# A change to a kernel

A Trainium2 kernel in Tile for eight cores. Each change is traced through the code before it is run; then its result is given, and at the end why.

## The inputs

From the reference program:

~~~python
kernel_name = 'mk_xattn_seq_d1_seqx_r4_2f29ba'
~~~

The reference program's inputs, by name, type and shape, before any split over the cores:

~~~text
x: bfloat16 [8, 256, 512]
ctx_2048: bfloat16 [8, 256, 512]
L0_xattn_ln1_w: bfloat16 [512]
L0_xattn_ln1_b: bfloat16 [512]
L0_xattn_ln2_w: bfloat16 [512]
L0_xattn_ln2_b: bfloat16 [512]
L0_xattn_maa_x: bfloat16 [512]
L0_xattn_maa_w1: bfloat16 [512, 160]
L0_xattn_maa_w2: bfloat16 [5, 32, 512]
L0_xattn_maa_stack: bfloat16 [5, 512]
L0_xattn_time_decay: bfloat16 [512]
L0_xattn_decay_w1: bfloat16 [512, 64]
L0_xattn_decay_w2: bfloat16 [64, 512]
L0_xattn_faaaa: bfloat16 [32, 16]
L0_xattn_Wr: bfloat16 [512, 512]
L0_xattn_Wk: bfloat16 [512, 512]
L0_xattn_Wv: bfloat16 [512, 512]
L0_xattn_Wg: bfloat16 [512, 512]
L0_xattn_Wo: bfloat16 [512, 512]
L0_xattn_gn_w: bfloat16 [512]
L0_xattn_gn_b: bfloat16 [512]
L0_xattn_ffn_maa_k: bfloat16 [512]
L0_xattn_ffn_maa_r: bfloat16 [512]
L0_xattn_ffn_Wk: bfloat16 [512, 512]
L0_xattn_ffn_Wr: bfloat16 [512, 512]
L0_xattn_ffn_Wv: bfloat16 [512, 512]
~~~

## The kernel

This version passes the check below.

~~~python
import concourse.bass as bass
from concourse import mybir
from concourse.libnrt import CoreAddress, get_dma_mask_from_physical, logical_to_physical_core_id
ACT = mybir.ActivationFunctionType
ALU = mybir.AluOpType
ET = mybir.EngineType
BF = mybir.dt.bfloat16
F32 = mybir.dt.float32
PRE = "L0_xattn_"
EPS = 1e-5
NWARM = 8
PIECES = ((0, 0, 256), (0, 256, 512), (1, 0, 256), (1, 256, 512))
def input_shard_spec():
    return {
        "x": (("core_a", "core_b", "hbm"), None, None),
        "ctx_2048": (("core_a", "core_b", "hbm"), None, None),
    }
def kernel(tc, ins, outs):
    nc = tc.nc
    g = {k[len(PRE):]: v for k, v in ins.items() if k.startswith(PRE)}
    x_d, ctx_d, out = ins["x"], ins["ctx_2048"], outs[0]
    V, S, G, T, Y = nc.vector, nc.scalar, nc.gpsimd, nc.tensor, nc.sync
    with (
        tc.sbuf_pool(name="sb", bufs=1) as sb,
        tc.psum_pool(name="pa", bufs=2) as pa,
        tc.psum_pool(name="pt", bufs=4) as pt,
    ):
        def tile(shape, dt, name, **kw):
            return sb.tile(shape, dt, name=name, **kw)
        def big(name):
            return pa.tile([128, 1024], F32, name=name, tag="A")
        def bank(name, shape=(128, 512), dt=F32):
            return pt.tile(list(shape), dt, name=name, tag="T")
        fl = lambda t: t[:].rearrange("p h j t -> p (h j t)")
        q128 = lambda ap: ap.rearrange("(a p) -> a p", p=128)
        def hj(name, dt=BF):
            return tile([128, 2, 4, 128], dt, name)
        def jh(ap):
            return ap.rearrange("p (j h t) -> p h j t", j=4, h=2)
        with tc.manual_schedule(engines={ET.PE, ET.Activation, ET.DVE, ET.Pool, ET.SP}):
            eps = tile([128, 1], F32, "eps")
            dum = tile([128, 1], F32, "dum")
            V.memset(eps[:], EPS)
            S.activation(dum[:], eps[:], ACT.Abs_reciprocal_sqrt)
            x_sb = tile([128, 2, 512], BF, "x_sb")
            xv = x_d[0].rearrange("(h p) e -> p h e", h=2)
            rows1 = tile([40, 128], BF, "rows1")
            rows2 = tile([28, 128], BF, "rows2")
            for h in range(2):
                Y.dma_start(out=x_sb[:, h, :], in_=xv[:, h, :])
            Y.dma_start(out=rows1[0:4, :], in_=q128(g["ln1_w"][:]))
            Y.dma_start(out=rows1[4:8, :], in_=q128(g["ln1_b"][:]))
            Y.dma_start(out=rows1[8:16, :], in_=ctx_d[0, 0:2, :].rearrange("r (a p) -> (r a) p", p=128))
            Y.dma_start(out=rows1[16:20, :], in_=q128(g["maa_x"][:]))
            Y.dma_start(out=rows1[20:40, :], in_=g["maa_stack"][:, :].rearrange("i (a p) -> (i a) p", p=128))
            w1 = tile([128, 4, 160], BF, "w1")
            Y.dma_start(out=w1[:], in_=g["maa_w1"][:, :].rearrange("(a p) f -> p a f", p=128))
            wvn = tile([128, 4, 512], BF, "wvn")
            Y.dma_start(out=wvn[:], in_=g["Wv"][:, :].rearrange("(a p) f -> p a f", p=128))
            m2a = tile([128, 512], BF, "m2a")
            m2b = tile([96, 512], BF, "m2b")
            dw1 = tile([128, 4, 96], BF, "dw1")
            dw2 = tile([65, 512], BF, "dw2")
            Y.dma_start(out=m2a[:], in_=g["maa_w2"][0:4].rearrange("i k e -> (i k) e"))
            Y.dma_start(out=dw1[:, :, 0:64], in_=g["decay_w1"][:, :].rearrange("(a p) f -> p a f", p=128))
            Y.dma_start(out=dw2[0:64, :], in_=g["decay_w2"][:, :])
            Y.dma_start(out=dw2[64:65, :], in_=g["time_decay"][:].unsqueeze(0))
            WT = {}
            def load_t(n):
                WT[n] = tile([128, 4, 512], BF, "wt_" + n)
                Y.dma_start_transpose(out=WT[n][:], in_=g[n][:, :])
            load_t("Wk")
            load_t("Wr")
            s0 = tile([128, 4, 16], BF, "s0")
            Y.dma_start(out=m2b[64:96, :], in_=g["maa_w2"][4])
            Y.dma_start(out=s0[:], in_=ctx_d[0, 2:18, :].flatten().rearrange("(j p d) -> p j d", j=4, p=128))
            for n, nm in enumerate(["faaaa", "gn_w", "gn_b", "ln2_w", "ln2_b", "ffn_maa_k", "ffn_maa_r"]):
                src = g[nm][:, :].rearrange("(a h) k -> a (h k)", a=4) if nm == "faaaa" else q128(g[nm][:])
                Y.dma_start(out=rows2[4 * n:4 * n + 4, :], in_=src)
            load_t("Wo")
            load_t("Wg")
            load_t("ffn_Wk")
            load_t("ffn_Wr")
            load_t("ffn_Wv")
            ident = tile([128, 128], BF, "ident")
            b1 = tile([128, 128], BF, "b1")
            ones = tile([128, 512], BF, "ones")
            V.memset(ones[:], 1.0)
            G.memset(ident[:], 0.0)
            G.affine_select(out=ident[:], in_=ident[:], compare_op=ALU.not_equal, fill=1.0, base=0,
                            pattern=[[-1, 128]], channel_multiplier=1)
            def hot(ap, n):
                for _ in range(n):
                    T.matmul(ap, lhsT=ones[:, 0:128], rhs=ones[:], start=True, stop=True, skip_group_check=True)
            def warm(n, w=512):
                wu = bank("wu")
                for _ in range(n):
                    T.matmul(wu[:, 0:w], lhsT=ones[:, 0:128], rhs=ones[:, 0:w], start=True, stop=True, skip_group_check=True)
            warm(NWARM)
            G.memset(b1[:], 1.0)
            bv = b1[:].rearrange("p (h d) -> p h d", d=16)
            G.affine_select(out=bv, in_=bv, compare_op=ALU.is_ge, fill=0.0, base=0,
                            pattern=[[-16, 8], [0, 16]], channel_multiplier=1)
            G.affine_select(out=bv, in_=bv, compare_op=ALU.is_ge, fill=0.0, base=15,
                            pattern=[[16, 8], [0, 16]], channel_multiplier=-1)
            b16 = tile([128, 128], BF, "b16")
            V.tensor_scalar(b16[:], b1[:], 1.0 / 16, None, ALU.mult)
            cmat = tile([128, 128], BF, "cmat")
            V.tensor_tensor(cmat[:], ident[:], b16[:], ALU.subtract)
            m4 = tile([128, 4], F32, "m4")
            lm_ = tile([128, 1], F32, "lm_")
            m8 = tile([128, 8], F32, "m8")
            V.reduce_sum(m8[:], ident[:].rearrange("p (i c) -> p c i", c=8), axis=mybir.AxisListType.X)
            V.reduce_sum(lm_[:], ident[:, 0:64], axis=mybir.AxisListType.X)
            V.reduce_sum(m4[:], b1[:, 0:128:16].rearrange("p (a v) -> p v a", v=4), axis=mybir.AxisListType.X)
            drep = tile([128, 4, 16, 16], F32, "drep")
            kbe = tile([128, 2, 512], BF, "kbe")
            kbo = tile([128, 2, 512], BF, "kbo")
            dh = tile([65, 256], BF, "dh")
            G.memset(drep[:, :, :, 0:1], 0.0)
            G.memset(kbe[:], 0.0)
            G.memset(kbo[:], 0.0)
            G.memset(dh[64:65, :], 1.0)
            cols1 = tile([128, 40], F32, "cols1")
            ln1w, ln1b, st0, st1 = (lambda j: cols1[:, j:j + 1]), (lambda j: cols1[:, 4 + j:5 + j]), cols1[:, 8:12], cols1[:, 12:16]
            mxc = lambda j: cols1[:, 16 + j:17 + j]
            st_1 = tile([128, 2, 6], F32, "st_1")
            mv_1 = tile([128, 2, 2], F32, "mv_1")
            sd_1 = tile([128, 2], F32, "sd_1")
            z1 = tile([128, 2, 512], BF, "z1")
            lnt = [bank("lnt%d" % i_, (128, 2, 2, 128), BF) for i_ in range(2)]
            def norm_a(src, st, mv, sd, h):
                V.bn_stats(st[:, h, :], src)
                V.bn_aggr(mv[:, h, :], st[:, h, :])
                S.activation(sd[:, h:h + 1], mv[:, h, 1:2], ACT.Abs_reciprocal_sqrt, bias=eps[:, 0:1])
            def norm_b(src, mv, sd, z, h):
                V.tensor_scalar(z, src, mv[:, h, 0:1], sd[:, h:h + 1], ALU.subtract, ALU.mult)
            norm_a(x_sb[:, 0, :], st_1, mv_1, sd_1, 0)
            norm_a(x_sb[:, 1, :], st_1, mv_1, sd_1, 1)
            tp = bank("tp1")
            for h in range(2):
                norm_b(x_sb[:, h, :], mv_1, sd_1, z1[:, h, :], h)
                for j in range(4):
                    T.transpose(lnt[j // 2][:, j % 2, h, :], z1[:, h, 128 * j:128 * j + 128], ident[:])
                if h == 0:
                    T.matmul(tp[:, 0:40], lhsT=rows1[:], rhs=ident[0:40, 0:40], start=True, stop=True)
            V.tensor_copy(cols1[:], tp[:, 0:40])
            S.activation(dum[:], sd_1[:, 1:2], ACT.Tanh)
            ext1 = tile([128, 4, 2, 136], BF, "ext1")
            V.tensor_copy(ext1[:, :, 0, 0:1], st1.unsqueeze(2))
            w1s = tile([128, 4, 160], BF, "w1s")
            for j in (0, 2, 1, 3):
                dst = ext1[:, j, :, 8:136].rearrange("p h (i c) -> p h c i", c=8)
                src = lnt[j // 2][:, j % 2, :, :].rearrange("p h (c i) -> p h c i", c=8)
                if j < 2:
                    V.tensor_scalar(dst, src, ln1w(j), ln1b(j), ALU.mult, ALU.add)
                else:
                    S.activation(dst, src, ACT.Identity, bias=ln1b(j), scale=ln1w(j))
            for j in range(2):
                G.tensor_scalar(w1s[:, j, :], w1[:, j, :], mxc(j), None, ALU.mult)
            G.tensor_copy(dw1[:, :, 64:96], w1[:, :, 128:160])
            for j in range(2, 4):
                S.activation(w1s[:, j, :], w1[:, j, :], ACT.Copy, scale=mxc(j))
            V.tensor_copy(ext1[:, :, 0, 1:8], ext1[:, :, 0, 128:135])
            V.tensor_copy(ext1[:, :, 1, 0:1], ext1[:, :, 0, 135:136])
            V.tensor_copy(ext1[:, :, 1, 1:8], ext1[:, :, 1, 128:135])
            xn = ext1[:, :, :, 8:136]
            sx = tile([128, 4, 2, 128], BF, "sx")
            V.tensor_tensor(sx[:], ext1[:, :, :, 0:128], xn, ALU.subtract)
            xnn = tile([128, 4, 257], BF, "xnn")
            sxn = tile([128, 4, 256], BF, "sxn")
            G.tensor_copy(xnn[:, :, 0:1], st1.unsqueeze(2))
            for h in range(2):
                G.tensor_copy(xnn[:, :, 1 + 128 * h:129 + 128 * h].rearrange("p j (c i) -> p j i c", c=8), xn[:, :, h, :].rearrange("p j (i c) -> p j i c", c=8))
            pxa = bank("pxa")
            pxr = lambda t, mm: t[0:mm, 0:256].rearrange("p (h t) -> p h t", h=2)
            def pre_lora(ps, c0, mm, part):
                for j in range(4):
                    T.matmul(pxr(ps, mm), lhsT=(w1s if part else w1)[:, j, c0:c0 + mm], rhs=(sx if part else xn)[:, j], start=(not part and j == 0), stop=(part == 1 and j == 3))
            wvc = tile([128, 4, 512], BF, "wvc")
            wps = []
            def wv_centre(es):
                ps = big("wvc01") if len(es) == 2 else bank("wvc%d" % es[0])
                for i_, e in enumerate(es):
                    for a in range(4):
                        T.matmul(ps[:, 512 * i_ + 128 * a:512 * i_ + 128 * a + 128], lhsT=wvn[:, a, 128 * e:128 * e + 128], rhs=cmat[:], start=True, stop=True)
                wps.append(ps)
            pre_lora(pxa, 0, 128, 0)
            wv_centre((0, 1))
            pre_lora(pxa, 0, 128, 1)
            wv_centre((2,))
            wv_centre((3,))
            V.tensor_copy(wvc[:, 0:2, :].rearrange("p a f -> p (a f)"), wps[0][:])
            xxa = tile([128, 256], BF, "xxa")
            xxb = tile([96, 256], BF, "xxb")
            S.activation(xxa[:], pxa[:, 0:256], ACT.Tanh)
            S.activation(wvc[:, 2, :], wps[1][:], ACT.Copy)
            V.tensor_copy(wvc[:, 3, :], wps[2][:])
            def lora_mm(o, i, j):
                lo = 32 * i if i < 4 else 64
                mw, xx = (m2a, xxa) if i < 4 else (m2b, xxb)
                T.matmul(o, lhsT=mw[lo:lo + 32, 128 * j:128 * j + 128], rhs=xx[lo:lo + 32, :], start=True, stop=True, tile_position=(lo, 0))
            stk = lambda i, j: cols1[:, 20 + 4 * i + j:21 + 4 * i + j]
            def lora(i, nm):
                ps = big("lora" + nm)
                for j in range(4):
                    lora_mm(ps[:, 256 * j:256 * j + 256], i, j)
                return lambda j: ps[:, 256 * j:256 * j + 256]
            def lora_t(i, nm, mid=None):
                ps = []
                for j2 in range(2):
                    ps.append(bank("lora%s%d" % (nm, j2)))
                    for j in range(2):
                        lora_mm(ps[j2][:, 256 * j:256 * j + 256], i, 2 * j2 + j)
                    if mid and j2 == 0:
                        mid()
                return lambda j: ps[j // 2][:, 256 * (j % 2):256 * (j % 2) + 256]
            def mix(ps, i, nm):
                lm = tile([128, 4, 2, 128], BF, "lm" + nm)
                for j in range(4):
                    V.scalar_tensor_tensor(lm[:, j].rearrange("p h t -> p (h t)"), ps(j), stk(i, j),
                                           sx[:, j].rearrange("p h t -> p (h t)"), ALU.add, ALU.mult)
                return lm
            def mix_s(ps, i, nm):
                lm = tile([128, 4, 2, 128], BF, "lm" + nm)
                for j in range(4):
                    S.activation(lm[:, j].rearrange("p h t -> p (h t)"), ps(j), ACT.Identity, bias=stk(i, j))
                V.tensor_tensor(lm[:], lm[:], sx[:], ALU.mult)
                return lm
            def mix_add(lm):
                V.tensor_tensor(lm[:], lm[:], xn, ALU.add)
            def proj(ps, src, w, js=range(4)):
                for j in js:
                    for e in range(4):
                        T.matmul(ps[:, 256 * j:256 * j + 256], lhsT=w[:, e, 128 * j:128 * j + 128], rhs=src(e), start=(e == 0), stop=(e == 3))
            of_ = lambda t: (lambda e: t[:, e, :, :])
            lw = lora(1, "w")
            lmw = mix(lw, 1, "w")
            lk = lora(0, "k")
            lmk = mix_s(lk, 0, "k")
            pd = bank("pd", (96, 256))
            for e in range(4):
                T.matmul(pd[:], lhsT=dw1[:, e, :], rhs=xn[:, e], start=(e == 0), stop=(e == 3))
            for e in range(4):
                T.matmul(pd[64:96, :], lhsT=w1s[:, e, 128:160], rhs=sx[:, e], start=False, stop=(e == 3), tile_position=(0, 64), skip_group_check=True)
            G.tensor_tensor(sxn[:], xnn[:, :, 0:256], xnn[:, :, 1:257], ALU.subtract)
            mix_add(lmk)
            for e in range(4):
                T.matmul(pd[0:64, :], lhsT=dw1[:, e, 0:64], rhs=lmw[:, e, :, :], start=False, stop=(e == 3), skip_group_check=True)
            S.activation(dh[0:64, :], pd[0:64, :], ACT.Tanh)
            S.activation(xxb[64:96, :].rearrange("p (h c i) -> p h i c", h=2, c=8), pd[64:96, :].rearrange("p (h i c) -> p h i c", h=2, c=8), ACT.Tanh)
            lv_ = lora(2, "v")
            lmg = tile([128, 4, 256], BF, "lmg", tag="z1")
            e1 = hj("e1", F32)
            kt, wt = hj("kt"), hj("wt")
            for j2 in range(2):
                pw = bank("pww%d" % j2)
                for j in range(2):
                    jj = 2 * j2 + j
                    T.matmul(pw[:, 256 * j:256 * j + 256], lhsT=dw2[:, 128 * jj:128 * jj + 128], rhs=dh[:], start=True, stop=True)
                S.activation(e1[:, :, 2 * j2:2 * j2 + 2, :], pw[:].rearrange("p (j h t) -> p h j t", j=2, h=2), ACT.Exp)
            pk = big("pk")
            proj(pk, of_(lmk), WT["Wk"], (0, 1))
            lrt = lora_t(3, "r")
            proj(pk, of_(lmk), WT["Wk"], (2, 3))
            lmv = mix(lv_, 2, "v")
            mix_add(lmv)
            S.activation(fl(wt), fl(e1), ACT.Exp, scale=-1.0)
            ts = tile([128, 960], F32, "ts")
            wl = tile([128, 896], BF, "wl")
            src, off, n = fl(e1), 0, 512
            for _ in range(4):
                pv = src.rearrange("p (m s c) -> p m s c", s=2, c=8)
                dst = ts[:, off:off + n]
                G.tensor_tensor(dst.rearrange("p (m c) -> p m c", c=8), pv[:, :, 0, :], pv[:, :, 1, :], ALU.add)
                src, off, n = dst, off + n, n // 2
            S.activation(wl[:, 0:512], ts[:, 0:512], ACT.Exp, scale=-1.0)
            S.activation(kt[:], jh(pk[:]), ACT.Copy)
            S.activation(wl[:, 512:896], ts[:, 512:896], ACT.Exp, scale=-1.0)
            lmr = mix(lrt, 3, "r")
            tp = bank("tp2")
            T.matmul(tp[:, 0:28], lhsT=rows2[:, :], rhs=ident[0:28, 0:28], start=True, stop=True)
            cols2 = tile([128, 28], F32, "cols2")
            V.tensor_copy(cols2[:], tp[:, 0:28])
            s0m = tile([128, 4], F32, "s0m")
            s0c = tile([128, 4, 16], BF, "s0c")
            V.reduce_sum(s0m[:], s0[:], axis=mybir.AxisListType.X)
            V.scalar_tensor_tensor(s0c[:], s0m[:].unsqueeze(2).to_broadcast([128, 4, 16]), -1.0 / 16, s0[:], ALU.mult, ALU.add)
            uc = lambda j: cols2[:, j:j + 1]
            ln2w, ln2b = (lambda j: cols2[:, 12 + j:13 + j]), (lambda j: cols2[:, 16 + j:17 + j])
            mkc = lambda j: cols2[:, 20 + j:21 + j]
            G.tensor_tensor(lmr[:], lmr[:], xn, ALU.add)
            gnh = tile([128, 8], F32, "gnh")
            ublk = tile([128, 4, 128], BF, "ublk")
            G.tensor_copy(gnh[:], cols2[:, 4:12])
            for j in range(4):
                G.tensor_scalar(ublk[:, j, :], b1[:], uc(j), None, ALU.mult)
            w2, w4, w8 = wl[:, 0:512], wl[:, 512:768], wl[:, 768:896]
            t16 = ts[:, 896:960].rearrange("p (h j c) -> p h j c", h=2, j=4)
            pn = big("vn")
            for h in range(2):
                for e in range(4):
                    T.matmul(pn[:, 512 * h:512 * h + 512], lhsT=lmv[:, e, h], rhs=wvc[:, e, :], start=(e == 0), stop=(e == 3))
            lgt = lora_t(4, "g")
            vz = tile([128, 8, 2, 512], BF, "vz")
            vn = tile([128, 2, 512], BF, "vn")
            def lr(t, l, s):
                return fl(t).rearrange("p (m s i c) -> p m s i c", s=2, i=l, c=8)[:, :, s, :, :]
            def wb(w, l, s):
                return w.rearrange("p (m s c) -> p m s c", s=2, c=8)[:, :, s, :].unsqueeze(2).to_broadcast([128, 64 // l, l, 8])
            S.activation(vn[:].rearrange("p a f -> p (a f)"), pn[:], ACT.Copy)
            kb, rf, rf16 = hj("kb"), hj("rf"), hj("rf16")
            kb8 = tile([128, 2, 4, 128], BF, "kb8", tag="lmw")
            f1 = lambda t, s: lr(t, 1, s).rearrange("p m i c -> p m (i c)")
            V.tensor_copy(f1(kb, 1), f1(kt, 1))
            V.tensor_tensor(f1(kb, 0), f1(kt, 0), f1(wt, 1), ALU.mult)
            V.tensor_tensor(lr(kb, 2, 0), lr(kb, 2, 0), wb(w2, 2, 1), ALU.mult)
            V.tensor_tensor(lr(kb, 4, 0), lr(kb, 4, 0), wb(w4, 4, 1), ALU.mult)
            def kb_transpose(lv, kb):
                tpk = bank("tpk%d" % lv, (128, 2, 512), BF)
                for h in range(2):
                    for j in range(4):
                        T.transpose(tpk[:, h, 128 * j:128 * j + 128], kb[:, h, j, :], ident[:])
                return tpk
            k8n = tile([128, 2, 512], BF, "k8n")
            tpk0 = kb_transpose(0, kb)
            V.tensor_tensor(lr(kb8, 8, 0), lr(kb, 8, 0), wb(w8, 8, 1), ALU.mult)
            V.tensor_copy(lr(kb8, 8, 1).rearrange("p m i c -> p m (i c)"), lr(kb, 8, 1).rearrange("p m i c -> p m (i c)"))
            tpk = kb_transpose(1, kb8)
            for j in range(4):
                S.activation(lmg[:, j, :], lgt(j), ACT.Identity, bias=stk(4, j))
            hv = lambda ap: ap.rearrange("p a (h s d) -> p (a h) s d", s=2, d=16)
            for s, dst in ((0, kbe), (1, kbo)):
                S.activation(hv(dst[:])[:, :, s, :], hv(tpk[:])[:, :, s, :], ACT.Copy)
            pr_ps = big("pr")
            proj(pr_ps, of_(lmr), WT["Wr"])
            for c in range(8):
                V.tensor_scalar(vz[:, c, :, :], vn[:], m8[:, c:c + 1], None, ALU.mult)
            pvt = bank("pvt", (128, 2, 4, 128), BF)
            for h in range(2):
                for j in range(4):
                    T.transpose(pvt[:, h, j, :], vn[:, h, 128 * j:128 * j + 128], ident[:])
            rt = hj("rt")
            S.activation(rt[:], jh(pr_ps[:]), ACT.Copy)
            for hh in range(2):
                S.activation(drep[:, :, :, 1 + 8 * hh:9 + 7 * hh], t16[:, hh, :, 0:8 - hh].unsqueeze(2).to_broadcast([128, 4, 16, 8 - hh]), ACT.Exp, scale=-1.0)
            vt = hj("vt")
            S.activation(k8n[:], tpk0[:], ACT.Copy, scale=lm_[:, 0:1])
            S.activation(vt[:], pvt[:], ACT.Copy)
            def r_decay():
                G.tensor_copy(f1(rf, 0), f1(rt, 0))
                G.tensor_tensor(f1(rf, 1), f1(rt, 1), f1(wt, 0), ALU.mult)
                G.tensor_tensor(lr(rf, 2, 1), lr(rf, 2, 1), wb(w2, 2, 0), ALU.mult)
                G.tensor_tensor(lr(rf, 4, 1), lr(rf, 4, 1), wb(w4, 4, 0), ALU.mult)
                G.tensor_tensor(lr(rf16, 8, 1), lr(rf, 8, 1), wb(w8, 8, 0), ALU.mult)
                sp2 = lambda t: t[:].rearrange("p h j (s t) -> p (h j) s t", s=2)[:, :, 0, :]
                G.tensor_copy(sp2(rf16), sp2(rf))
            v8 = lambda t: fl(t).rearrange("p (m n) -> p m n", n=64)
            chain = {1: v8(rt)}
            def band_a(d):
                n = 64 - 8 * d
                pr = tile([128, 16, n], BF, "pr%d" % d, tag="pr%d" % d)
                if d >= 2:
                    gd = tile([128, 16, 64], BF, "gd%d" % d, tag="gd%d" % (d % 3))
                    V.tensor_tensor(gd[:, :, 8 * d:64], chain[d - 1][:, :, 8 * d:64], v8(wt)[:, :, 8:64 - 8 * (d - 1)], ALU.mult)
                    chain[d] = gd[:]
                V.tensor_tensor(pr[:], (chain[d] if d else v8(rt))[:, :, 8 * d:64], v8(kt)[:, :, 0:n], ALU.mult)
                return pr
            def band_s(d, pr):
                n = 64 - 8 * d
                sbv = tile([128, 2, 8 * n], BF, "sbv%d" % d, tag="sbv%d" % d)
                if d >= 4:
                    ps = bank("sb%d" % d)
                    T.matmul(ps[:, 0:16 * n], lhsT=b1[:], rhs=pr[:], start=True, stop=True)
                    S.activation(sbv[:].rearrange("p b x -> p (b x)"), ps[:, 0:16 * n], ACT.Copy)
                    return sbv
                for b in range(2):
                    ps = bank("sb%d%d" % (d, b))
                    if d == 0:
                        for j in range(4):
                            T.matmul(ps[:, 128 * j:128 * j + 128], lhsT=ublk[:, j, :], rhs=pr[:, 8 * b + 2 * j:8 * b + 2 * j + 2, :], start=True, stop=True)
                    else:
                        T.matmul(ps[:, 0:8 * n], lhsT=b1[:], rhs=pr[:, 8 * b:8 * b + 8, :], start=True, stop=True)
                    S.activation(sbv[:, b, :], ps[:, 0:8 * n], ACT.Copy)
                return sbv
            def band_b(d, sbv, E=V):
                n = 64 - 8 * d
                md = tile([128, 16, n], BF, "md%d" % d, tag="md%d" % (d % 4))
                E.tensor_tensor(md[:], sbv[:].rearrange("p b (a n) -> p (b a) n", n=n), v8(vt)[:, :, 0:n], ALU.mult)
                for b in range(2):
                    T.matmul(OUT[b][:].rearrange("p j (h n) -> p (j h) n", h=2)[:, :, 8 * d:64],
                             lhsT=ident[:], rhs=md[:, 8 * b:8 * b + 8, :], start=(d == 0), stop=False, skip_group_check=True)
            def state16():
                ps = pa.tile([128, 4, 16, 16], F32, name="st16", tag="A")
                for j in range(4):
                    for h in range(2):
                        nn = 8 - h
                        for s, kbx in ((0, kbe), (1, kbo)):
                            for q in range(4):
                                ch = 128 * j + 32 * q
                                T.matmul(ps[32 * q:32 * q + 32, j, :, 1 + 8 * h:1 + 8 * h + nn].rearrange("p d c -> p c d"),
                                         lhsT=kbx[:, h, ch:ch + 32], rhs=vz[:, 0:nn, h, ch + 16 * s:ch + 16 * s + 16],
                                         start=(s == 0), stop=(s == 1), tile_position=(0, 32 * q), skip_group_check=True)
                for j in range(4):
                    T.matmul(ps[:, j, :, 0:1], lhsT=ident[:], rhs=s0c[:, j, :].unsqueeze(2), start=True, stop=True)
                return ps
            s8 = [tile([128, 8, 4, 4, 16], BF, "s8%d" % h) for h in range(2)]
            s16 = [tile([128, 8, 4, 4, 16], BF, "s16%d" % h) for h in range(2)]
            stc = tile([128, 4, 16, 16], BF, "stc", tag="x5")
            def state8(h, v2, ps=None):
                ps = ps or big("st8%d%d" % (h, v2))
                views = [ps[:, 512 * i_:512 * i_ + 512].rearrange("p (j c d) -> p j c d", j=4, d=16) for i_ in range(2)]
                for i_, pv in enumerate(views):
                    v = 2 * v2 + i_
                    for j in range(4):
                        for q in range(2):
                            ch = 128 * j + 64 * q
                            T.matmul(pv[64 * q:64 * q + 64, j, :, :], lhsT=k8n[:, h, ch:ch + 64],
                                     rhs=vz[:, :, h, ch + 16 * v:ch + 16 * v + 16], start=True, stop=True, tile_position=(0, 64 * q))
                def evac(es=(0, 1)):
                    for i_ in es:
                        pv = views[i_]
                        v = 2 * v2 + i_
                        S.activation(s8[h][:, :, :, v, :].rearrange("p c j d -> p j c d"), pv, ACT.Copy, scale=m4[:, v:v + 1])
                return evac
            w8_ = lambda h, c8, j: s8[h][:, c8, j].rearrange("p s d -> p (s d)")
            w16 = lambda h, c8, j: s16[h][:, c8, j].rearrange("p s d -> p (s d)")
            def inter(sw, rr_, lo, h, c8s):
                for c8 in c8s:
                    for j in range(4):
                        for q in range(2):
                            sl = slice(64 * q, 64 * q + 64)
                            T.matmul(OUT[h][sl, j, lo + c8:128:8], lhsT=sw(h, c8, j)[sl], rhs=rr_[sl, h, j, lo + c8:128:8],
                                     start=False, stop=(lo == 64 and c8 == 7), tile_position=(64 * q, 64 * q), skip_group_check=True)
            a, sv, OUT = {}, {}, []
            ps16 = state16()
            G.tensor_tensor(lmg[:], lmg[:], sxn[:], ALU.mult)
            G.tensor_tensor(lmg[:], lmg[:], xnn[:, :, 1:257], ALU.add)
            r_decay()
            a[0] = band_a(0)
            a[1] = band_a(1)
            sv[0] = band_s(0, a[0])
            state8(0, 0)()
            sv[1] = band_s(1, a[1])
            V.tensor_tensor_scan(stc[:].rearrange("p j d c -> p (j d c)"), drep[:].rearrange("p j d c -> p (j d c)"), ps16[:].rearrange("p j d c -> p (j d c)"), 0.0, ALU.mult, ALU.add)
            def s16_mask(h, p_):
                V.tensor_scalar(s16[h][:, :, :, p_, :].rearrange("p c j d -> p j d c"), stc[:, :, :, 8 * h:8 * h + 8], m4[:, p_:p_ + 1], None, ALU.mult)
            for p_ in range(4):
                s16_mask(0, p_)
            pg = big("pg")
            proj(pg, lambda e: lmg[:, e, :], WT["Wg"])
            OUT.extend(bank("OUT%d" % h, (128, 4, 128)) for h in range(2))
            gn = tile([128, 4, 2, 128], BF, "gn", tag="lmv")
            ev = state8(0, 1)
            S.activation(dum[:], sv[1][:, 0, 0:1], ACT.Silu)
            ev()
            band_b(0, sv[0])
            a[2] = band_a(2)
            sv[2] = band_s(2, a[2])
            S.activation(gn[:].rearrange("p j h t -> p (j h t)"), pg[:], ACT.Silu)
            band_b(1, sv[1])
            inter(w16, rf16, 0, 0, range(8))
            a[3] = band_a(3)
            sv[3] = band_s(3, a[3])
            S.activation(dum[:], gn[:, 0, 0, 0:1], ACT.Abs_reciprocal_sqrt, bias=eps[:, 0:1], scale=0.0)
            a[4] = band_a(4)
            sv[4] = band_s(4, a[4])
            band_b(2, sv[2])
            a[5] = band_a(5)
            sv[5] = band_s(5, a[5])
            ev0 = state8(1, 0)
            band_b(3, sv[3])
            gnb = [tile([128, 4, 128], BF, "gnb%d" % h) for h in range(2)]
            gnw = [tile([128, 4, 128], BF, "gnw%d" % h) for h in range(2)]
            for t, o in ((gnw, 0), (gnb, 4)):
                for h in range(2):
                    G.tensor_tensor(t[h][:], gn[:, :, h], gnh[:, o:o + 4].unsqueeze(2).to_broadcast([128, 4, 128]), ALU.mult)
            wkm = [tile([128, 4, 512], BF, "wkm%d" % i_, tag=("wvn", "wvc")[i_]) for i_ in range(2)]
            G.tensor_tensor(wkm[0][:], WT["ffn_Wk"][:], cols2[:, 20:24].unsqueeze(2).to_broadcast([128, 4, 512]), ALU.mult)
            G.tensor_tensor(wkm[1][:], WT["ffn_Wk"][:], wkm[0][:], ALU.subtract)
            for d in (6, 7):
                a[d] = band_a(d)
            pvb = big("pvb")
            for d in (4, 5, 6, 7):
                if d < 6:
                    inter(w8_, rf, 64, 0, (0, 1, 2, 3) if d == 4 else (4, 5, 6, 7))
                    sv[d + 2] = band_s(d + 2, a[d + 2])
            for d in (4, 5, 6, 7):
                band_b(d, sv[d])
            ev0((0,))
            for p_ in range(4):
                s16_mask(1, p_)
            px = [bank("px%d" % h_) for h_ in range(2)]
            def gn_b(h, es=range(4)):
                for e in es:
                    T.matmul(px[h][:], lhsT=gnb[h][:, e, :], rhs=WT["Wo"][:, e, :], start=False, stop=False)
            x1 = [tile([128, 512], BF, "x1%d" % h) for h in range(2)]
            st_2 = [tile([128, 1, 6], F32, "st_2%d" % h) for h in range(2)]
            mv_2 = [tile([128, 1, 2], F32, "mv_2%d" % h) for h in range(2)]
            sd_2 = [tile([128, 1], F32, "sd_2%d" % h) for h in range(2)]
            z2 = [tile([128, 512], BF, "z2%d" % h) for h in range(2)]
            ext2 = [tile([128, 4, 129], BF, "ext2%d" % h) for h in range(2)]
            V.tensor_copy(ext2[0][:, :, 0:1], st0.unsqueeze(2))
            sx2 = [tile([128, 4, 128], BF, "sx2%d" % h) for h in range(2)]
            yT = [tile([128, 4, 128], BF, "yT%d" % h) for h in range(2)]
            pv2 = {}
            sq = [tile([128, 512], BF, "sq%d" % h) for h in range(2)]
            sd = [tile([128, 4, 128], BF, "sdv%d" % h) for h in range(2)]
            og = [tile([128, 4, 128], BF, "og%d" % h) for h in range(2)]
            nat = lambda t: t.rearrange("p j (c i) -> p j i c", c=8)
            prm = lambda t: t.rearrange("p j (i c) -> p j i c", c=8)
            def gn_a(h):
                S.activation(sq[h][:], OUT[h][:].rearrange("p j t -> p (j t)"), ACT.Square)
            def gn_o(h):
                V.tensor_tensor(nat(og[h][:]), prm(OUT[h][:]), nat(gnw[h][:]), ALU.mult)
            def gn_v(h):
                pv2[h] = pvb[:, 512 * h:512 * h + 512]
                T.matmul(pv2[h], lhsT=b16[:], rhs=sq[h][:], start=True, stop=True)
                S.activation(sd[h][:].rearrange("p j t -> p (j t)"), pv2[h], ACT.Abs_reciprocal_sqrt, bias=eps[:, 0:1])
            def gn_y(h):
                V.tensor_tensor(nat(yT[h][:]), nat(og[h][:]), prm(sd[h][:]), ALU.mult)
            def gn_w(h):
                for e in range(4):
                    T.matmul(px[h][:], lhsT=yT[h][:, e, :], rhs=WT["Wo"][:, e, :], start=False, stop=(e == 3))
            th_ = [tile([128, 512], BF, "th%d" % h) for h in range(2)]
            fm = [tile([128, 512], BF, "fm%d" % h) for h in range(2)]
            mine = [tile([128, hi - lo], BF, "mine%d" % p_) for p_, (h, lo, hi) in enumerate(PIECES)]
            every_ = tile([128, 2, 8, 512], BF, "every", tag="vz")
            every = [every_[:, h].rearrange("p r f -> p (r f)")[:, 8 * lo:8 * hi].rearrange("p (r f) -> p r f", r=8) for h, lo, hi in PIECES]
            l2 = {}
            def ln2_x(h):
                S.activation(x1[h][:], px[h][:], ACT.Copy)
            def ln2_s(h):
                norm_a(px[h][:], st_2[h], mv_2[h], sd_2[h], 0)
            def ln2_z(h):
                norm_b(px[h][:], mv_2[h], sd_2[h], z2[h][:], 0)
                l2[h] = bank("l2%d" % h, (128, 4, 128), BF)
                for j in range(4):
                    T.transpose(l2[h][:, j, :], z2[h][:, 128 * j:128 * j + 128], ident[:])
            def ln2_b(h, es, E):
                for j in es:
                    dst = ext2[h][:, j, 1:129]
                    if E is V:
                        V.tensor_scalar(dst, l2[h][:, j, :], ln2w(j), ln2b(j), ALU.mult, ALU.add)
                    else:
                        S.activation(dst, l2[h][:, j, :], ACT.Identity, bias=ln2b(j), scale=ln2w(j))
            def ln2_d(h):
                V.tensor_tensor(sx2[h][:], ext2[h][:, :, 0:128], ext2[h][:, :, 1:129], ALU.subtract)
            kk = {}
            xkr = {}
            xk = [tile([128, 2, 128], BF, "xk%d" % h) for h in range(2)]
            def ffn_xk(h):
                for e in (2, 3):
                    V.scalar_tensor_tensor(xk[h][:, e - 2, :], sx2[h][:, e, :], mkc(e), ext2[h][:, e, 1:129], ALU.mult, ALU.add)
            def ffn_x(h):
                xkr[h] = tile([128, 4, 128], BF, "xr%d" % h)
                t, n = xkr[h], 3 - h
                for e in range(n, 4):
                    V.scalar_tensor_tensor(t[:, e, :], sx2[h][:, e, :], cols2[:, 24 + e:25 + e], ext2[h][:, e, 1:129], ALU.mult, ALU.add)
                G.tensor_tensor(t[:, 0:n], sx2[h][:, 0:n], cols2[:, 24:24 + n].unsqueeze(2).to_broadcast([128, n, 128]), ALU.mult)
                G.tensor_tensor(t[:, 0:n], t[:, 0:n], ext2[h][:, 0:n, 1:129], ALU.add)
            def ffn_k(h, es):
                pkk[h] = kr_[0][:, 512 * h:512 * h + 512]
                for e in es:
                    for i_ in ((1, 0) if e < 2 else (2,)):
                        w = wkm[i_] if e < 2 else WT["ffn_Wk"]
                        x_ = ext2[h][:, e, i_:128 + i_] if e < 2 else xk[h][:, e - 2, :]
                        for j in range(4):
                            T.matmul(pkk[h][:, 128 * j:128 * j + 128], lhsT=w[:, e, 128 * j:128 * j + 128], rhs=x_,
                                     start=(e == 0 and i_ == 1 and j == 0), stop=(e == 3 and j == 3), skip_group_check=True)
            def ffn_kk(h):
                kk[h] = tile([128, 4, 128], BF, "kk%d" % h)
                rl = tile([128, 512], BF, "rl%d" % h)
                S.activation(rl[:], pkk[h], ACT.Relu, scale=0.5 ** 0.5)
                V.tensor_tensor(kk[h][:].rearrange("p j t -> p (j t)"), rl[:], rl[:], ALU.mult)
            def ffn_r(h, t):
                prr[h] = kr_[1][:, 512 * h:512 * h + 512]
                for e in range(4):
                    T.matmul(prr[h], lhsT=xkr[h][:, e, :], rhs=WT["ffn_Wr"][:, e, :], start=(e == 0), stop=(e == 3))
                if t:
                    ffn_t(h)
            def ffn_t(h):
                S.activation(th_[h][:], prr[h], ACT.Tanh, scale=0.5)
            def ffn_b1(p_):
                h, lo, hi = PIECES[p_]
                pf[p_] = bank("pf%d" % p_, (128, hi - lo))
                for e in range(4):
                    T.matmul(pf[p_][:], lhsT=kk[h][:, e, :], rhs=WT["ffn_Wv"][:, e, lo:hi], start=(e == 0), stop=(e == 3))
            def ffn_b2(p_):
                h, lo, hi = PIECES[p_]
                V.scalar_tensor_tensor(fm[h][:, lo:hi], th_[h][:, lo:hi], 1.0, pf[p_][:], ALU.add, ALU.mult)
                V.tensor_tensor(mine[p_][:], fm[h][:, lo:hi], x1[h][:, lo:hi], ALU.add)
            pkk, prr, pf = {}, {}, {}
            for h in range(2):
                T.matmul(px[h][:], lhsT=ident[:], rhs=x_sb[:, h, :], start=True, stop=False)
            gn_b(0, (0, 1))
            gn_a(0)
            gn_o(0)
            ev0((1,))
            gn_v(0)
            gn_y(0)
            gn_b(0, (2, 3))
            ev = state8(1, 1)
            ev()
            kr_ = [big("kr0")]
            inter(w16, rf16, 0, 1, range(4))
            gn_w(0)
            inter(w16, rf16, 0, 1, range(4, 8))
            inter(w8_, rf, 64, 1, range(8))
            ln2_s(0)
            gn_b(1, (0, 1))
            gn_a(1)
            ln2_z(0)
            gn_v(1)
            gn_b(1, (2, 3))
            ln2_b(0, (0, 1), V)
            ln2_b(0, (2, 3), S)
            gn_o(1)
            gn_y(1)
            ln2_d(0)
            ffn_xk(0)
            ffn_x(0)
            V.tensor_copy(ext2[1][:, :, 0:1], ext2[0][:, :, 128:129])
            ffn_k(0, (0, 1))
            gn_w(1)
            ln2_x(0)
            ffn_k(0, (2, 3))
            ln2_s(1)
            kr_.append(big("kr1"))
            ffn_r(0, False)
            ln2_z(1)
            ffn_kk(0)
            S.activation(dum[:], sd_2[1][:], ACT.Tanh)
            ffn_t(0)
            ln2_x(1)
            ln2_b(1, range(4), V)
            ln2_d(1)
            ffn_b1(0)
            ffn_b1(1)
            ffn_b2(0)
            ffn_xk(1)
            ffn_x(1)
            ffn_k(1, range(4))
            ffn_b2(1)
            ffn_kk(1)
            ffn_r(1, True)
            ffn_b1(2)
            ffn_b1(3)
            ffn_b2(2)
            ffn_b2(3)
        with tc.collective(replica_groups=[list(range(8))], shared_outs=every, sems=len(PIECES)) as cc:
            for arm in tc.SwitchCoreId([ET.Pool, ET.SP], n=128):
                me_l = arm.logical
                rank = me_l % 8
                base = me_l - rank
                to0 = [get_dma_mask_from_physical(logical_to_physical_core_id(base + r, 0), logical_to_physical_core_id(base, 0)) for r in range(8)]
                if rank:
                    peer = CoreAddress.from_physical(logical_to_physical_core_id(base, 0))
                    for h in range(len(PIECES)):
                        cc.remote_dma(every[h][:, rank, :], mine[h][:], remote_sem=cc.sems[h], pid=peer.pnc, routing_id=peer.rid, dma_engine_mask=to0[rank])
                else:
                    cc.wait_entry_barrier(synchronizes=[])
                    for p_, (h, lo, hi) in enumerate(PIECES):
                        o = out[:, 128 * h:128 * h + 128, lo:hi].rearrange("b p e -> p b e")
                        Y.dma_start(out=o[:, 0], in_=mine[p_][:])
                        cc.wait_inc(cc.sems[p_], sum(bin(m).count("1") for m in to0[1:]), acquire=[every[p_]])
                        Y.dma_start(out=o[:, 1:8], in_=every[p_][:, 1:8])
~~~

## The check

Each version is built for the chip and then run in the instruction-level simulator with its race detector on. The run must end, and the outputs must be finite and agree with the reference within bounds. A version can fail by a data race, a semaphore race, a deadlock, NaN or inf, wrong values, a read of memory that it has not written, or a refusal by the build. The simulator fills memory that was never written with NaN and refuses most reads of bytes that still belong to an earlier tile. Tile gives a tile its slot at its first write; tiles of one tag take their slots in the order in which the code first writes them, while other ready work may be reordered; a deadlock over slots is found when the kernel is built. The race detector takes semaphore waits and drains, with what follows from them, as order. Queue order serves between TensorE's matmuls and transposes, except in the row-tile case below; on another engine it does not order a compute instruction's write after an earlier compute instruction's read, whatever the distance. It also counts as data races, when nothing orders them, two engines on one PSUM bank and 32-partition quadrant, reads included; two matmuls from different row tiles of one tiling mode into one bank and quadrant; and two Pool instructions in which different Q7 cores both read or both write the same 16 partitions, the cores being counted from each operand's start partition. A wait on an engine's compute instruction covers its earlier compute instructions. Most reads of SBUF or PSUM bytes last written under another tensor's name are refused, padding included.

## Change 1, to the kernel above

~~~diff
--- before.py
+++ after.py
@@ -531,19 +531,25 @@
             def ln2_x(h):
                 S.activation(x1[h][:], px[h][:], ACT.Copy)
             def ln2_s(h):
-                norm_a(px[h][:], st_2[h], mv_2[h], sd_2[h], 0)
+                if h == 0:
+                    norm_a(px[h][:], st_2[h], mv_2[h], sd_2[h], 0)
+                    return
+                V.bn_stats(st_2[h][:, 0, :], px[h][:])
+                V.bn_aggr(mv_2[h][:, 0, :], st_2[h][:, 0, :])
+                G.tensor_scalar(sd_2[h][:], mv_2[h][:, 0, 1:2], EPS, -0.5, ALU.add, ALU.pow)
             def ln2_z(h):
                 norm_b(px[h][:], mv_2[h], sd_2[h], z2[h][:], 0)
-                l2[h] = bank("l2%d" % h, (128, 4, 128), BF)
-                for j in range(4):
-                    T.transpose(l2[h][:, j, :], z2[h][:, 128 * j:128 * j + 128], ident[:])
+                ps = [bank("l2%d%d" % (h, i_), (128, 4 - 2 * h, 128), BF) for i_ in range(1 + h)]
+                l2[h] = [ps[0][:, j, :] if h == 0 or j < 2 else ps[1][:, j - 2, :] for j in range(4)]
+                for j in range(4):
+                    T.transpose(l2[h][j], z2[h][:, 128 * j:128 * j + 128], ident[:])
             def ln2_b(h, es, E):
                 for j in es:
                     dst = ext2[h][:, j, 1:129]
                     if E is V:
-                        V.tensor_scalar(dst, l2[h][:, j, :], ln2w(j), ln2b(j), ALU.mult, ALU.add)
+                        V.tensor_scalar(dst, l2[h][j], ln2w(j), ln2b(j), ALU.mult, ALU.add)
                     else:
-                        S.activation(dst, l2[h][:, j, :], ACT.Identity, bias=ln2b(j), scale=ln2w(j))
+                        S.activation(dst, l2[h][j], ACT.Identity, bias=ln2b(j), scale=ln2w(j))
             def ln2_d(h):
                 V.tensor_tensor(sx2[h][:], ext2[h][:, :, 0:128], ext2[h][:, :, 1:129], ALU.subtract)
             kk = {}
@@ -554,7 +560,7 @@
                     V.scalar_tensor_tensor(xk[h][:, e - 2, :], sx2[h][:, e, :], mkc(e), ext2[h][:, e, 1:129], ALU.mult, ALU.add)
             def ffn_x(h):
                 xkr[h] = tile([128, 4, 128], BF, "xr%d" % h)
-                t, n = xkr[h], 3 - h
+                t, n = xkr[h], 2
                 for e in range(n, 4):
                     V.scalar_tensor_tensor(t[:, e, :], sx2[h][:, e, :], cols2[:, 24 + e:25 + e], ext2[h][:, e, 1:129], ALU.mult, ALU.add)
                 G.tensor_tensor(t[:, 0:n], sx2[h][:, 0:n], cols2[:, 24:24 + n].unsqueeze(2).to_broadcast([128, n, 128]), ALU.mult)
@@ -613,9 +619,9 @@
             ln2_z(0)
             gn_v(1)
             gn_b(1, (2, 3))
+            gn_o(1)
             ln2_b(0, (0, 1), V)
             ln2_b(0, (2, 3), S)
-            gn_o(1)
             gn_y(1)
             ln2_d(0)
             ffn_xk(0)
@@ -624,20 +630,20 @@
             ffn_k(0, (0, 1))
             gn_w(1)
             ln2_x(0)
+            S.activation(dum[:], x1[0][:, 0:1], ACT.Tanh)
             ffn_k(0, (2, 3))
             ln2_s(1)
+            ffn_kk(0)
             kr_.append(big("kr1"))
-            ffn_r(0, False)
+            ffn_r(0, True)
+            ffn_b1(0)
             ln2_z(1)
-            ffn_kk(0)
-            S.activation(dum[:], sd_2[1][:], ACT.Tanh)
-            ffn_t(0)
+            ffn_b1(1)
+            ln2_b(1, (0, 1), V)
+            ln2_b(1, (2, 3), S)
+            ffn_b2(0)
             ln2_x(1)
-            ln2_b(1, range(4), V)
             ln2_d(1)
-            ffn_b1(0)
-            ffn_b1(1)
-            ffn_b2(0)
             ffn_xk(1)
             ffn_x(1)
             ffn_k(1, range(4))
~~~

### Trace

1. The hunks, in order.
 - `ln2_s`: for h = 1 the inverse deviation moves from ACT to Pool, `G.tensor_scalar(sd_2[h][:], mv_2[h][:, 0, 1:2], EPS, -0.5, ALU.add, ALU.pow)`.
 - `ln2_z` and `ln2_b`: `l2[h]` becomes a list of four APs, over one bank for h = 0 and two for h = 1 (PSUM tag "T").
 - `ffn_x`: `n` is 2 for both halves.
 - `gn_o(1)` moves ahead of `ln2_b(0, ...)` on DVE.
 - Tail: the Tanh dummy now reads `x1[0]`; `ffn_kk(0)`, `ffn_r(0, True)` and `ffn_b1(0)` come before `ln2_z(1)`; `ffn_b1(1)` comes directly after it; `ln2_b(1)` is split between V and S; `ffn_b2(0)` sits before `ln2_x(1)`.

2. Pool operands. `mv_2[1]` is [128, 1, 2] F32 and the slice `[:, 0, 1:2]` is [128, 1] in SBUF. `sd_2[1]` is [128, 1] F32 in SBUF. The Trainium skill's PSUM page bars GpSimd from PSUM; neither operand is there, and the PSUM read stays in `V.bn_stats`. Is pow itself accepted on Pool? The Trainium skill does not say. Two-operation tensor_scalar is the instruction's form, all operands are fp32, and nothing printed refuses it; a small doubt stays. The value is (var + 1e-5)^-0.5, the same quantity as `Abs_reciprocal_sqrt` with bias eps. Variance is nonnegative, so the base is at least 1e-5 and no NaN arises.

3. Do Pool neighbours conflict? Before it come the two `G.tensor_tensor` of `ffn_x(0)`, then the pow, then those of `ffn_x(1)`. All start at partition 0 with 128 partitions, so core k keeps its own 16. Their outputs (`xr0`, `sd_20`-style tiles, `xr1`) are distinct tiles. DVE writes `mv_2[1]`, Pool reads it, and DVE reads `sd_2[1]` in `norm_b`: tracked tile accesses across engines, for which Tile makes the semaphores. No race here.

4. Shapes in `ln2_z`. h = 0: `range(1)` gives one bank named l200 of (128, 4, 128) bf16, 1024 bytes; entries j = 0..3 are `ps[0][:, j, :]`. h = 1: `range(2)` gives l210 and l211 of (128, 2, 128), 512 bytes each; j = 0, 1 use `ps[0][:, j]`, j = 2, 3 use `ps[1][:, 0]` and `[:, 1]`. In bounds, and names are unique. Transposes write unit-step, even runs of 128, so bf16 elements land at their own addresses. Each [128, 128] entry is written before `ln2_b` reads the same j.

5. Can V and S meet in a bank? For h = 1, V reads j = 0, 1 in l210 and S reads j = 2, 3 in l211: different banks. For h = 0 both read l200, but Tile orders same-bank accesses by two engines within a tensor. PE writes l211 while V might read l210; again separate banks and tiles.

6. Slots of tag "T" (four). Before `ln2_z(0)`: OUT0, OUT1, px0, px1.
 - l200 takes OUT0's slot; its readers `gn_a(0)` and `gn_o(0)` are earlier.
 - pf0 is next. OUT1 is released by `gn_a(1)` and `gn_o(1)`, px0 by `ln2_x(0)`, l200 by `ln2_b(0)`; all precede it in the code.
 - l210 and l211 take the other two of those slots.
 - pf1 now finds px1, pf0, l210 and l211 live: a full tag.

7. Is that full tag a deadlock? PE stands at the first matmul of `ffn_b1(1)`. Which release needs something behind it on PE? l210 is released by `ln2_b(1, (0, 1), V)`. On DVE the queue before it is `norm_b(px[1])`, preceded by the kk multiply; it needs the transposes, which lie before pf1 on PE, and `cols2`. l211 is released by ACT's Identity pair, which follows `ffn_t(0)`; that needs `ffn_r(0)`, before pf1 on PE. px1 goes after `ln2_x(1)` on ACT, behind that pair. pf0 goes after `ffn_b2(0)`, which needs `th_[0]`, pf0 and `x1[0]`. None of the four needs pf1. Whichever slot is picked, PE stalls and then continues. pf2 and pf3 come after further releases. The cost is time, not a cycle.

8. Other queue cycles. PE: `gn_w(1)`, `ffn_k(0, (2, 3))`, `ffn_r(0)`, `ffn_b1(0)`, transposes(1), `ffn_b1(1)`. DVE: `bn_stats(1)` needs `gn_w(1)`; the kk(0) multiply needs ACT Relu, which needs `ffn_k(0, (2, 3))`; `norm_b(1)` needs Pool. ACT: Copy to x1[0], dummy Tanh, Relu, `ffn_t(0)`, the Identity pair, Copy to x1[1]. Pool's pow needs `bn_aggr` and the earlier `ffn_x(0)` work, which feeds `ffn_r(0)`. Each need points backwards in code order, so the chain ends.

9. Tag "A": `kr0` is live. `kr1` takes pvb's slot, whose last use is `gn_v(1)`'s ACT read, earlier in the code. pkk uses the two banks of kr0 and prr those of kr1; `ffn_kk(0)` sets up nothing that `kr_[1]` lacks, and `ffn_r` is called after the append.

10. `ffn_x` with n = 2, h = 0: V writes e = 2, 3 with columns 26 and 27; Pool writes `t[:, 0:2]` with columns 24:26. All four columns are covered, without overlap. The scale is the same `ffn_maa_r`.

11. `gn_o(1)` earlier: it reads OUT1 after the `inter` calls on PE, which precede `ln2_z(0)`, and `gnw[1]` from Pool. `gn_y(1)` still follows it. ACT's `gn_a(1)` on the same bank is ordered with it by Tile.

12. The Tanh dummy reads `x1[0][:, 0:1]`, written by `ln2_x(0)` just before on ACT; a tracked dependence. The removed dummy was the reader of `sd_2[1]` and only warmed a table; the removed wait guards no data. The ScalarE page says a back-end pass loads the set each activation needs, so wrong-table results do not follow. `ffn_b2(0)` has `x1[0]`, `th_[0]` and pf0 written earlier, and `ln2_d(1)` follows both ext2[1] halves and its column 0 copy.

13. Weighing: the riskiest new access is the first write of pf1 into a full tag; it closes because `ln2_b(1, (0, 1), V)` depends only on earlier PE work. The Pool pow is the remaining uncertainty. No fault was found; the forecast is a pass.

Verdict before the run: it passes the check (chance of passing: 80 in 100).

### Result

The version was refused by the build.

~~~text
AssertionError: tensor_scalar on nc.gpsimd: op0=add and op1=pow must each be one of bypass, add, subtract, mult, max, min, is_equal, is_gt, is_ge, is_le, is_lt, the Pool engine's TENSOR_SCALAR op set (neuron-cc: NCC_IXCG966 "Instruction engine check failed (Pool)"; a bit-vector op pair is a Vector-engine-only form there, NCC_IBIR766). not_equal and the bit-vector ops run on nc.vector.tensor_scalar; divide, pow, mod and abs_max on neither engine's tensor_scalar
~~~

## Trying a fix

The message names `tensor_scalar` on nc.gpsimd with op0=add and op1=pow. Only the change's line `G.tensor_scalar(sd_2[h][:], mv_2[h][:, 0, 1:2], EPS, -0.5, ALU.add, ALU.pow)` has that pair. Add is in the Pool set and pow is not, so the build stops before any ordering matters. Step 2 doubted pow but let it pass. No other printed `tensor_scalar` uses pow. Moving it to `V` would not help, since the message bars pow on both engines' `tensor_scalar`. This repair supplies (var + EPS)^-0.5 by a form that the kernel already builds, which is `norm_a` with `ACT.Abs_reciprocal_sqrt`. The change wants no such activation after the Tanh dummy, so `ln2_s(1)` also has to move ahead of that dummy; the rest of the reordering stays.

~~~diff
--- before.py
+++ after.py
@@ -532,10 +532,5 @@
                 S.activation(x1[h][:], px[h][:], ACT.Copy)
             def ln2_s(h):
-                if h == 0:
-                    norm_a(px[h][:], st_2[h], mv_2[h], sd_2[h], 0)
-                    return
-                V.bn_stats(st_2[h][:, 0, :], px[h][:])
-                V.bn_aggr(mv_2[h][:, 0, :], st_2[h][:, 0, :])
-                G.tensor_scalar(sd_2[h][:], mv_2[h][:, 0, 1:2], EPS, -0.5, ALU.add, ALU.pow)
+                norm_a(px[h][:], st_2[h], mv_2[h], sd_2[h], 0)
             def ln2_z(h):
                 norm_b(px[h][:], mv_2[h], sd_2[h], z2[h][:], 0)
@@ -631,7 +626,7 @@
             gn_w(1)
             ln2_x(0)
+            ln2_s(1)
             S.activation(dum[:], x1[0][:, 0:1], ACT.Tanh)
             ffn_k(0, (2, 3))
-            ln2_s(1)
             ffn_kk(0)
             kr_.append(big("kr1"))
~~~

No pow remains, and `norm_a` already builds for h = 0. ACT's reciprocal root waits for `bn_aggr` on DVE, hence for `gn_w(1)`, which precedes `ffn_k(0, (2, 3))` on PE, so no cycle arises. No tile is added. The remaining risk is what the refusal hid: `pf1` meets four live tiles of tag "T" (`px1`, `pf0`, `l210`, `l211`), yet `ln2_b(1, (0, 1), V)` can free `l210` without later PE work. A pass is likely. Chance of passing: 85 in 100.

The patched version passed the check.

The run confirms that the build accepts the patched version and the whole check passes; it was not run on a chip. The patch cures the fault, because no pow is left. It gives up Pool's share of the inverse deviation: ACT computes it again, and the Tanh dummy and the Relu of `ffn_kk(0)` now queue behind it. The `ln2_s` hunk alone removes what the message refused; that hunk was not run without the move of `ln2_s(1)`. The try's "has to move" is therefore too strong: the message asks for no move, and the run does not show that one is needed.

## Why change 1 failed

The deciding rule is the builder's, given in its message: each operation of a Pool `tensor_scalar` is checked by name against a fixed set. The operands, [128, 1] fp32 in SBUF, are not what is refused. Before the change `norm_a` kept these lines within the rule: both halves took the inverse deviation from an ACT activation, and the kernel's `G.tensor_scalar` calls used mult alone.

On a chip. The build refuses this version, so no program exists and nothing reaches a chip.

The trace in hindsight. Step 2 went wrong. It asked the right question, "Is pow itself accepted on Pool?", and then closed it with "nothing printed refuses it", an absence of a rule. It assumed that the legality of the two-operation form carries over to every ALU operation. The kernel before the change nowhere uses `ALU.pow`. That made the operation new to this kernel and the likeliest refusal, though settling it needs the builder's own operation set.

Step 9's clause that `ffn_kk(0)` "sets up nothing that `kr_[1]` lacks" says nothing; what matters is that the only PSUM that `ffn_kk` reads is `pkk[h]`, a view of `kr_[0]`. Step 12 calls the removed dummy "the reader of `sd_2[1]`"; `norm_b` in `ln2_z(1)` reads it too, before and after the change.

Step 13 ranked the first write of pf1 as the riskiest access and left the pow as a remainder; the pow, the one operation that no printed line supports, belonged first. The slot argument in steps 6 and 7 agrees with the patched version, which keeps the order of those PSUM tiles' first writes and passed.

To carry over. When a change moves arithmetic to Pool's `tensor_scalar`, check each ALU operation by name against that engine's set for that instruction; pow is in neither Pool's nor the Vector engine's.
